# A change to a kernel

A Trainium2 kernel in Tile for eight cores. Each change is traced through the code before it is run; then its result is given, and at the end why.

## The inputs

From the reference program:

~~~python
kernel_name = 'mk_adaln_d1_jaxref_r4_cf4cc1'
~~~

The reference program's inputs, by name, type and shape, before any split over the cores:

~~~text
L0_attn_x: bfloat16 [4, 2048, 256]
L0_attn_Wq: bfloat16 [256, 256]
L0_attn_Wk: bfloat16 [256, 256]
L0_attn_Wv: bfloat16 [256, 256]
L0_attn_Wo: bfloat16 [256, 256]
L0_ffn_norm_gamma: bfloat16 [256]
L0_ffn_slot_norm_gamma: bfloat16 [256]
L0_ffn_slot_embeds: bfloat16 [8, 128, 256]
L0_ffn_w1: bfloat16 [8, 256, 1024]
L0_ffn_b1: bfloat16 [8, 1024]
L0_ffn_w2: bfloat16 [8, 1024, 256]
L0_ffn_b2: bfloat16 [8, 256]
L0_c: bfloat16 [4, 256]
L0_wmod: bfloat16 [256, 1536]
~~~

## The kernel

This version passes the check below. Parts that the changes do not touch are left out, as marked.

~~~python
import numpy as np
import ml_dtypes
import concourse.bass as bass
import concourse.tile as tile
from concourse import mybir
from concourse.libnrt import (
    PhysicalAddress,
    get_dma_mask_from_physical,
    logical_to_physical_core_id,
)
F32, F16, BF = mybir.dt.float32, mybir.dt.float16, mybir.dt.bfloat16
ACT, ALU, AX = mybir.ActivationFunctionType, mybir.AluOpType, mybir.AxisListType
S, D, H, NQ = 2048, 256, 16, 1024
NB = 8
NEG = -1.0e30
BIG = 3.0e38
def input_shard_spec():
    b = ("core_a", "core_b")
    return {
        "L0_attn_x": (b, None, None),
        "L0_c": (b, None),
        "L0_ffn_w1": ("hbm", None, None),
        "L0_ffn_b1": ("hbm", None),
        "L0_ffn_w2": ("hbm", None, None),
        "L0_ffn_b2": ("hbm", None),
    }
CH = [(0, 2), (2, 4), (4, 6), (6, 8)]
def _tables():
# ... lines 29 to 36 left out
    for p in range(2):
# ... lines 38 to 40 left out
        csk[p] = np.tile(np.concatenate([c, c, -s, s], 0), (4, 1))
# ... lines 42 to 45 left out
        csq[p] = np.tile(np.concatenate([c, c, -s, s], 0), (4, 1))
        po = np.arange(128)
        kt = np.where(po < 64, 2 * po + p, 2 * (po - 64) + 1 - p)
        mt[p] = np.tile(np.where(kt[None, :] <= (2 * r + p)[:, None], 0.0, NEG), (2, 1))
# ... lines 50 to 65 left out
        ident=np.eye(128).astype(np.float16), identb=np.eye(128).astype(bf),
# ... lines 67 to 84 left out
def kernel(tc, ins, outs):
    nc = tc.nc
    out = outs[0]
    pe, act, dve, pool, sp = nc.tensor, nc.scalar, nc.vector, nc.gpsimd, nc.sync
    T = {k: nc.inline_tensor(v, name="tab_" + k) for k, v in _tables().items()}
    pid = nc.partition_id()
# ... lines 91 to 94 left out
    with st:
        P1 = st.enter_context(tc.tile_pool(name="sb", bufs=1))
        RT = st.enter_context(tc.tile_pool(name="rot", bufs=2))
        PT = st.enter_context(tc.tile_pool(name="pt", bufs=5))
        PSS = st.enter_context(tc.tile_pool(name="pss", bufs=2, space=bass.MemoryType.PSUM))
        PSA = st.enter_context(tc.tile_pool(name="psa", bufs=1, space=bass.MemoryType.PSUM))
        PSM = st.enter_context(tc.tile_pool(name="psm", bufs=3, space=bass.MemoryType.PSUM))
        def sb(name, shape, dt, tag=None):
            return P1.tile(shape, dt, name=name, tag=tag or name)
        late = [None]
        def psm(dt=F32):
            if late[0] is not None:
                late[0] += 1
                if late[0] % 5 > 2:
                    r = PSS.tile([128, 2, 512], F32, name="s", tag="s")[:, 0, :]
                    return r if dt == F32 else r.bitcast(dt)
            return PSM.tile([128, 512 if dt == F32 else 1024], dt, name="m", tag="m")
        AV2 = PSA.tile([128, 2, 256], F32, name="av", tag="av")
        avn = [0]
        def psa():
            avn[0] += 1
            return AV2[:, avn[0] % 2, :]
        def pss():
            return PSS.tile([128, 2, 512], F32, name="s", tag="s")
        x = ins["L0_attn_x"]
        xv = x[0].rearrange("(j r two) d -> two r j d", r=64, two=2)
        X = sb("X", [128, 16, 256], BF, "X")
        def load_x(a, b):
            sp.dma_start(out=X[0:64, a:b, :], in_=xv[bass.ds(par, 1), :, a:b, :].squeeze(0))
            sp.dma_start(out=X[64:128, a:b, :], in_=xv[bass.ds(opar, 1), :, a:b, :].squeeze(0))
# ... lines 125 to 128 left out
        def load_w(n):
            act.dma_start(out=Wn[n][:], in_=ins["L0_attn_" + n].rearrange("(t p) i -> p t i", p=128))
        ident = sb("ident", [128, 128], F16)
        identb = sb("identb", [128, 128], BF)
        SUMM = sb("SUMM", [128, 128], F16)
# ... lines 134 to 141 left out
        load_w("Wq")
        def tab(name, shape, key, a, b, dt=F16, t=None, eng=sp):
            t = t or sb(name, shape, dt)
            eng.dma_start(out=t[:, a:b], in_=T[key][bass.ds(par, 1), :, a:b].squeeze(0))
            return t
        CSQ = tab("CSQ", [128, NQ], "csq", 0, 512)
        CSK = tab("CSK", [128, S], "csk", 0, 512)
        sp.dma_start(out=SUMM[:], in_=T["summ"][:, :])
        load_x(4, 8)
        sp.dma_start(out=onec[:], in_=T["onec"][:, :])
        MQ = tab("MQ", [128, 256], "mq", 0, 256, dt=BF)
        sp.dma_start(out=Wn["Wv"][:], in_=ins["L0_attn_Wv"].rearrange("(t p) i -> p t i", p=128))
        MT = tab("MT", [128, 128], "mt", 0, 128, dt=BF)
# ... lines 155 to 158 left out
        sp.dma_start(out=wmod[:, :, 512:1536], in_=wmv[:, :, 512:1536])
        sp.dma_start(out=Wn["Wo"][:], in_=ins["L0_attn_Wo"].rearrange("(t p) i -> p t i", p=128))
        xq = sb("xq", [128, NB, 256], BF)
        xqv = x[0].rearrange("(i n two) d -> two n i d", n=128, two=2)
        sp.dma_start(out=xq[:], in_=xqv[bass.ds(par, 1), :, :, :].squeeze(0))
        SE = sb("SE", [128, 8, 256], BF)
        se = ins["L0_ffn_slot_embeds"].rearrange("(two e) s d -> two s e d", two=2)
        sp.dma_start(out=SE[:, 0:4, :], in_=se[bass.ds(par, 1), :, :, :].squeeze(0))
        sp.dma_start(out=SE[:, 4:8, :], in_=se[bass.ds(opar, 1), :, :, :].squeeze(0))
        gam = sb("gam", [128, 256], BF)
        sp.dma_start(out=gam[:], in_=ins["L0_ffn_norm_gamma"][:].partition_broadcast(128))
        sgam = sb("sgam", [128, 2], BF)
        sp.dma_start(out=sgam[:], in_=ins["L0_ffn_slot_norm_gamma"].rearrange("(k p) -> p k", p=128))
        b1 = sb("b1", [128, 1024], BF)
        b2 = sb("b2", [128, 256], BF)
        SEL = sb("SEL", [128, 4, 128], BF)
# ... lines 175 to 181 left out
        NEGM = sb("NEGM", [128, 4, 4, 128], F16)
        pool.memset(NEGM[:, 0:2], 0.0)
        V = sb("V", [128, 16, 16, 32], BF, "V")
# ... lines 185 to 199 left out
        XN = sb("XN", [128, NB, 258], F16)
        pool.memset(XN[:, :, 256:257], 1.0)
        mones = sb("mones", [128, 128], F16)
        pool.memset(mones[:], -1.0)
        oneh = sb("oneh", [128, 1], F16)
        pool.memset(oneh[:], 1.0)
        RALL = sb("RALL", [128, 4, 32], F32)
# ... lines 207 to 245 left out
        GA, GB = mbc[:, 0, :], mbc[:, 3, :]
        WP = {}
# ... lines 248 to 262 left out
        WO = sb("WO", [128, 4, 256], F16)
        b1T = sb("b1T", [128, 8, 4], F32)
# ... lines 265 to 279 left out
        hT = sb("hT", [128, 2, S], F16, "hT")
        KT = sb("KT", [128, 4, S], F16, "KT")
        QE = [sb("QE", [128, 4, NQ], F16), sb("QO", [128, 4, NQ], F16)]
# ... lines 283 to 285 left out
        def bn_tiles(a, b):
            for t in range(a, b):
                b6 = RT.tile([128, 6], F32, name="b6")
                dve.bn_stats(b6[:], X[:, t, :])
                dve.bn_aggr(mv[:, t, :], b6[:])
        def rstd_tiles(a, b):
            act.activation(rstd[:, a:b], mv[:, a:b, 1], ACT.Ln, bias=epst[:, 0:1])
            act.activation(rstd[:, a:b], rstd[:, a:b], ACT.Exp, scale=-0.5)
        def xhat(ch):
            xl = RT.tile([128, 4, 256], F16, name="xl")
            for i in range(4):
                t = 4 * ch + i
                dve.tensor_scalar(xl[:, i, :], X[:, t, :], mv[:, t, 0:1], rstd[:, t:t + 1], op0=ALU.subtract, op1=ALU.mult)
            return xl
        def h_gen(ch, early):
# ... lines 301 to 306 left out
            else:
# ... lines 308 to 312 left out
                xl = RT.tile([128, 4, 256], F16, name="xl")
# ... lines 314 to 326 left out
        def rope_gen(jobs, early, on_act=False):
            pend = None
            def fin(t_, job):
                p2 = psm()
                pe.matmul(p2[:], SUMM[:], t_[:], start=True, stop=True)
                dst, bias = job[3], job[4]
                src = p2[:] if len(dst.shape) == 2 else p2[:].rearrange("p (g q) -> p g q", g=2)
                if early or on_act:
                    act.activation(dst, src, ACT.Identity, bias=bias)
                elif isinstance(bias, float):
                    dve.tensor_copy(dst, src)
                else:
                    dve.tensor_scalar(dst, src, bias, None, op0=ALU.add)
            for job in jobs:
# ... lines 341 to 345 left out
                t_ = RT.tile([128, 512], F16, name="rope", bufs=3)
# ... lines 347 to 362 left out
        def wsel(w, g):
            return lambda kc: w[:, kc, 4 * g:4 * g + 4].rearrange("p h x f -> p (h x f)")
        def k_jobs(ch):
            cs = slice(512 * ch, 512 * ch + 512)
            return [([(slice(0, 512), wsel(WP["Wk"], g))], lambda kc: hT[:, kc, cs], CSK[:, cs], KT[:, g, cs], onec[:, 0:1]) for g in range(4)]
        QB = {}
        def q_jobs(a):
            cs = slice(128 * a, 128 * a + 256)
            hv = hT[:].rearrange("p k (j n) -> p k j n", n=128)
            QB[a] = qb = RT.tile([128, 4, 256], F16, name="qb")
            return [([(slice(256 * u, 256 * u + 256), wsel(WP["Wq"], g + u)) for u in range(2)], lambda kc: hv[:, kc, 2 * a:2 * a + 4, 0:64],
                     CSQ[:, cs].unsqueeze(1).to_broadcast([128, 2, 256]), qb[:, g:g + 2, :], 0.0) for g in (0, 2)]
# ... lines 375 to 387 left out
        def neg_max(i, mx, off):
            dst = NEGM[:, i % 4].rearrange("p g (h r) -> p r h g", r=32)[:, 16]
            dve.tensor_scalar(dst, mx, -1.0, off, op0=ALU.mult, op1=ALU.add)
        def sampled_max(a, b):
            mp = RT.tile([128, 2, 4, 4], F32, name="mps")
# ... lines 393 to 405 left out
        def row_max(i, qb):
            mp = RT.tile([128, 4, 4, 4], F32, name="mp")
            nch = (256 * (i + 1) + 511) // 512
            for g in range(4):
                yield g, 0
                for hf in range(2):
                    for ch in range(nch):
                        w = min(512, 256 * (i + 1) - 512 * ch)
                        ps = pss()
                        for h2 in range(2):
                            if qb is None:
                                r0, n = 64 * h2, 64
                                q_ = QE[hf][r0:r0 + n, g, 128 * i:128 * i + 128]
                            else:
                                r0, n = 32 * (2 * h2 + hf), 32
                                q_ = qb[r0:r0 + n, g, 128 * (i % 2):128 * (i % 2) + 128]
                            pe.matmul(ps[:, h2, 0:w], q_, KT[r0:r0 + n, g, 512 * ch:512 * ch + w], start=True, stop=True)
                        if ch == nch - 1:
                            for h2 in range(2):
                                pe.matmul(ps[:, h2, w - 256:w], identb[:], MQ[:], start=False, stop=True, skip_group_check=True)
                        dve.tensor_reduce(mp[:, ch, hf:4:2, g], ps[:, :, 0:w], axis=AX.X, op=ALU.max)
            if nch > 1:
                mx = RT.tile([128, 4, 4], F32, name="mx")
                dve.tensor_reduce(mx[:], mp[:, 0:nch].rearrange("p c h g -> p h g c"), axis=AX.X, op=ALU.max)
                neg_max(i, mx[:], 0.0)
            else:
                neg_max(i, mp[:, 0], 0.0)
        def add_max(a, early, again=False):
            cs = slice(128 * a, 128 * a + 256)
            for g in range(4):
# ... lines 436 to 441 left out
                if not src:
                    qm = RT.tile([128, 256], F16, name="qm")
# ... lines 444 to 453 left out
        OT = sb("OT", [128, 4, NQ], F16, "OT")
# ... lines 455 to 457 left out
        def fill(budget):
# ... lines 459 to 462 left out
            while credit[0] > 0 and sum(steps) < 3:
# ... lines 464 to 475 left out
                except StopIteration:
                    fillers.remove(f)
        def run(gen):
            for _ in gen:
                pass
        def drain(n):
            norm_step(True)
            while len(fillers) > n:
                try:
                    next(fillers[0][0])
                except StopIteration:
                    fillers.pop(0)
        done = set()
        def add(*gens):
            def chain():
                for g in gens:
                    if isinstance(g, str):
                        done.add(g)
                    else:
                        yield from g
            fillers.append([chain(), clock[0]])
        def after(key):
            while key not in done:
                yield 0, 1
        def need(key):
            for f in list(fillers):
                if key in done:
                    return
                for _ in f[0]:
                    if key in done:
                        return
                fillers.remove(f)
        def normalise(av, g, a, b):
            nq = 128 * (b - a)
            t1 = RT.tile([128, 256], F32, name="t1", bufs=2)
# ... lines 511 to 516 left out
            t2 = RT.tile([128, 256], F16, name="t2", bufs=1)
# ... lines 518 to 522 left out
        norms = []
        def norm_step(all_=False):
            while norms:
                try:
                    next(norms[0])
                    if not all_:
                        return
                except StopIteration:
                    norms.pop(0)
# ... lines 532 to 547 left out
        def attend(g, a, b, budget):
            us = _units(a, b)
            st_ = [None, False]
            for u, segs in enumerate(us):
# ... lines 552 to 555 left out
                for hf in range(2):
# ... lines 557 to 566 left out
                    p_ = PT.tile([128, 2, 512], BF, name="p", tag="p")
# ... lines 568 to 575 left out
        x1 = sb("x1", [128, NB, 256], F32, "X")
        xnT = sb("xnT", [128, 2, NQ], F16)
# ... lines 578 to 580 left out
        def token_side(a, b):
            for i in range(a, b):
# ... lines 583 to 587 left out
                b6 = RT.tile([128, 6], F32, name="b6")
# ... lines 589 to 594 left out
            for t in range(a, b, 2):
                for i in (t, t + 1):
                    hh[i] = h2 = RT.tile([128, 256], F16, name="h2", bufs=4)
# ... lines 598 to 601 left out
                for i in (t, t + 1):
                    jk = RT.tile([128, 256], F32, name="jk")
# ... lines 604 to 621 left out
        snT = sb("snT", [128, 2, 1024], F16)
        def slot_side():
            sq_ = sb("sqs", [128, 8], F32)
            sn = sb("sn", [128, 8, 256], F16, "OUT")
            for e in range(8):
                jk = RT.tile([128, 256], F32, name="jk")
# ... lines 628 to 645 left out
        A = sb("A", [128, 8, 258], F32, "A")
        CT = sb("CT", [128, 8, NQ], F16, "CT")
        def dispatch(a, b, first):
            for es in ([4, 5, 6, 7], [0, 1, 2, 3]):
                yield from dispatch_half(a, b, first, es)
        LMX = sb("LMX", [128, NB, 2], F32)
        def slot_max(a, b, es, Mb):
            n = 128 * (b - a)
            k = 512 // n
            for e in range(es[0], es[-1] + 1, k):
                ps = psm()
                for u in range(k):
                    for kc in range(2):
                        pe.matmul(ps[:, n * u:n * u + n], snT[:, kc, 128 * (e + u):128 * (e + u) + 128], xnT[:, kc, 128 * a:128 * b], start=(kc == 0), stop=(kc == 1))
                dve.tensor_reduce(Mb[:, e:e + k], ps[:].rearrange("p (u n) -> p u n", u=k), axis=AX.X, op=ALU.max)
                yield 1024, 0
        def dispatch_half(a, b, first, es, share=True, premax=None):
            R = b - a
            e0 = es[0]
            hs = e0 // 4
            H = slice(e0, e0 + 4)
            Db = sb("Db", [128, 4, 512], F16, "hT")
            Mb = premax
            if Mb is None:
                Mb = RT.tile([128, 8], F32, name="Mb")
                yield from slot_max(a, b, es, Mb)
            mh = RT.tile([128, 4], F16, name="mh")
            dd = RT.tile([128, 4], F32, name="dd")
# ... lines 674 to 678 left out
            dgm = RT.tile([128, 4, 128], F16, name="dgm")
# ... lines 680 to 706 left out
        def combine_weights(a, b):
            mh = RT.tile([128, 2], F16, name="cmh")
            dg = RT.tile([128, 2, 128], F16, name="cdg")
            dve.tensor_tensor(mh[:], LMX[:, a:b, 0], LMX[:, a:b, 1], op=ALU.max)
            dve.tensor_tensor(dg[:], ident[:].unsqueeze(1).to_broadcast([128, 2, 128]), mh[:].unsqueeze(2).to_broadcast([128, 2, 128]), op=ALU.mult)
            yield 0, 1
            dg_ = dg[:].rearrange("p i t -> p (i t)").unsqueeze(1).to_broadcast([128, 2, 256])
            for e in range(0, 8, 2):
                ps = psm()
                for u in range(2):
                    for kc in range(2):
                        pe.matmul(ps[:, 256 * u:256 * u + 256], snT[:, kc, 128 * (e + u):128 * (e + u) + 128], xnT[:, kc, 128 * a:128 * b], start=(u == 0 and kc == 0), stop=True, skip_group_check=True)
                pe.matmul(ps[:].rearrange("p (u t) -> p u t", u=2), mones[:], dg_, start=False, stop=True, skip_group_check=True)
                act.activation(CT[:, e:e + 2, 128 * a:128 * b], ps[:].rearrange("p (u t) -> p u t", u=2), ACT.Exp)
                yield 1536, 0
        groups = [list(range(8))]
        Ap = sb("Ap", [128, 4, 258], F32)
        EP = sb("EP", [128, 4, 256], BF)
        gat = nc.dram_tensor("gat", [4, 4, 2, 128, 2, 256], BF, kind="Internal")
        cc = st.enter_context(tc.collective(replica_groups=groups, shared_outs=[Ap[:], EP[:], gat[:, :, :, :, :, :]], sems=6))
        EN = mybir.EngineType
        M46 = sb("M46", [128, 8], F32)
        M68 = sb("M68", [128, 8], F32)
        E_HI, E_LO = [4, 5, 6, 7], [0, 1, 2, 3]
        def ffn(k):
            if k == 0:
                yield from token_side(0, 4)
                yield from dispatch(0, 4, True)
            else:
                yield from token_side(4, 6)
                yield from slot_max(4, 6, E_HI, M46)
                yield from slot_max(4, 6, E_LO, M46)
        combined = []
        def combine(tiles):
            for a in tiles:
                while cready[0] < a + 2 and not stop[0]:
                    yield 0, 1
                if stop[0]:
                    return
                yield from combine_weights(a, a + 2)
                combined.append(a)
        stop = [False]
        cready = [0]
        def startup():
# ... lines 751 to 777 left out
            return h1
        def q_all(a, on_act=False):
            yield from rope_gen(q_jobs(a), False, on_act)
            yield 0, 1
            yield from max_all(a)
        def max_all(a):
            yield from sampled_max(a, a + 2)
            yield 0, 1
            yield from add_max(a, False)
        with tc.manual_schedule(engines={EN.PE, EN.DVE, EN.Activation}):
            h1 = startup()
        with tc.manual_schedule(engines={EN.PE, EN.DVE}):
            done.update("k0%d" % g for g in range(4))
            done.add("v0")
            def tokens(ch, h, on_act=False):
                jobs = k_jobs(ch)
                seq = [h, q_all(2 * ch, on_act), "q%d" % ch]
                for g in range(4):
                    seq += [rope_gen(jobs[g:g + 1], False, on_act), "k%d%d" % (ch, g)]
                    if g == 0:
                        seq += [v_gen(ch, on_act), "v%d" % ch]
                return seq
# ... lines 800 to 831 left out
            okt = RT.tile([128, 258], F32, name="jk", tag="jk")[:, 0:128]
            okt2 = RT.tile([128, 258], F32, name="jk", tag="jk")[:, 0:128]
            last = token_side(6, 8)
            late[0] = 0
            def early():
                for g in rest:
                    yield from g
                for a in (0,):
                    if a not in combined:
                        combined.append(a)
                        yield from combine_weights(a, a + 2)
            side = early()
            def step(n):
                for _ in range(n):
                    next(side, None)
# ... lines 847 to 859 left out
            run(last)
            run(side)
        bad = nc.values_load(flag[:], min_val=0, max_val=1, skip_runtime_bounds_check_because="comparison result is 0 or 1")
        with tc.If(bad != 0):
            late[0] = None
            for i in range(NB):
                run(row_max(i, None))
# ... lines 867 to 880 left out
        W1 = sb("W1", [128, 4, 2, 1024], BF, "KT")
        W2 = sb("W2", [128, 4, 8, 256], BF, "V")
        for e in range(4):
            sp.dma_start(out=W1[:, e], in_=ins["L0_ffn_w1"][e].rearrange("(k p) h -> p k h", p=128))
            sp.dma_start(out=W2[:, e], in_=ins["L0_ffn_w2"][e].rearrange("(k p) d -> p k d", p=128))
        late[0] = None
        def token_logits(t, es):
            ps = pss()
            for u in range(2):
                for kc in range(2):
                    pe.matmul(ps[:, u, :], xnT[:, kc, 128 * (t + u):128 * (t + u) + 128], snT[:, kc, 128 * es[0]:128 * es[0] + 512], start=(kc == 0), stop=True, skip_group_check=True)
            return ps
        def row_maxima(t, es, ps):
            dve.tensor_reduce(LMX[:, t:t + 2, es[0] // 4], ps[:], axis=AX.X, op=ALU.max)
        def diag(mh):
            dgm = RT.tile([128, 4, 128], F16, name="dgm")
            dve.tensor_tensor(dgm[:], ident[:].unsqueeze(1).to_broadcast([128, 4, 128]), mh[:].unsqueeze(2).to_broadcast([128, 4, 128]), op=ALU.mult)
            return dgm
        def weights_of(es, ss, dgm):
            Db = sb("Db", [128, 4, 512], F16, "hT")
            for x_ in range(2):
                for u in range(2):
                    pe.matmul(ss[x_][:, u, :], mones[:], dgm[:].rearrange("p e s -> p (e s)"), start=False, stop=True, skip_group_check=True)
                act.activation(Db[:, 2 * x_:2 * x_ + 2, :], ss[x_][:], ACT.Exp)
            return Db
        def sums(e, Db):
            ps = psm()
            for i in range(4):
                pe.matmul(ps[:, 0:257], Db[:, i, 128 * (e % 4):128 * (e % 4) + 128], XN[:, 4 + i, 0:257], start=(i == 0), stop=(i == 3))
            return ps
        HI, LO = slice(4, 8), slice(0, 4)
        man = tc.manual_schedule(engines={EN.PE, EN.DVE, EN.Activation})
        man.__enter__()
        s4 = token_logits(4, E_HI)
        row_maxima(4, E_HI, s4)
        run(slot_max(6, 8, E_HI, M68))
        s6 = token_logits(6, E_HI)
        mh = RT.tile([128, 4], F16, name="mh")
        dd = RT.tile([128, 2, 4], F32, name="dd2")
        dve.tensor_tensor(M46[:, HI], M46[:, HI], A[:, HI, 257], op=ALU.max)
        dve.tensor_tensor(mh[:], M46[:, HI], M68[:, HI], op=ALU.max)
        dve.tensor_tensor(dd[:, 0], A[:, HI, 257], mh[:], op=ALU.subtract)
        act.activation(dd[:, 0], dd[:, 0], ACT.Exp)
        dgm = diag(mh)
        row_maxima(6, E_HI, s6)
        dve.tensor_copy(A[:, HI, 257], mh[:])
        Db = weights_of(E_HI, (s4, s6), dgm)
        run(slot_max(6, 8, E_LO, M68))
        dve.tensor_tensor(M46[:, LO], M46[:, LO], A[:, LO, 257], op=ALU.max)
        dve.tensor_tensor(M46[:, LO], M46[:, LO], M68[:, LO], op=ALU.max)
        for e in E_HI:
            ps = sums(e, Db)
            dve.scalar_tensor_tensor(A[:, e, 0:257], A[:, e, 0:257], dd[:, 0, e - 4:e - 3], ps[:, 0:257], op0=ALU.mult, op1=ALU.add)
        man.__exit__(None, None, None)
        def send(arm, to, dst, src, sem):
            ph = logical_to_physical_core_id(to, arm.node_id_4, trn_type="TRN2")
            pa = PhysicalAddress.from_phys(ph)
            mask = get_dma_mask_from_physical(arm.pa.phys, ph)
            cc.remote_dma(dst, src, remote_sem=sem, pid=pa.pnc, routing_id=pa.rid, dma_engine_mask=mask)
            return bin(mask).count("1")
        for arm in tc.SwitchCoreId([mybir.EngineType.Pool]):
            n_inc = send(arm, arm.logical ^ 1, Ap[:], A[:, 4:8, :], cc.sems[0])
        man = tc.manual_schedule(engines={EN.PE, EN.DVE, EN.Activation})
        man.__enter__()
        s4 = token_logits(4, E_LO)
        s6 = token_logits(6, E_LO)
        row_maxima(4, E_LO, s4)
        row_maxima(6, E_LO, s6)
        if 2 not in combined:
            run(combine_weights(2, 4))
        pden = psa()
        rden = sb("rden", [128, NB], F32)
        def totals(a, b):
            for i in range(a, b):
                for e in range(8):
                    pe.matmul(pden[:, i:i + 1], CT[:, e, 128 * i:128 * i + 128], oneh[:], start=(i == a and e == 0), stop=True, skip_group_check=True)
        totals(0, 4)
        cc.wait_inc(cc.sems[0], n_inc, acquire=[Ap[:]])
        mh = RT.tile([128, 4], F16, name="mh")
        dd = RT.tile([128, 2, 4], F32, name="dd2")
        dve.tensor_tensor(mh[:], M46[:, LO], Ap[:, :, 257], op=ALU.max)
        dgm = diag(mh)
        dve.tensor_tensor(dd[:, 0], A[:, LO, 257], mh[:], op=ALU.subtract)
        dve.tensor_tensor(dd[:, 1], Ap[:, :, 257], mh[:], op=ALU.subtract)
        act.activation(dd[:], dd[:], ACT.Exp)
        Db = weights_of(E_LO, (s4, s6), dgm)
        cw = combine_weights(4, 6)
        next(cw)
        next(cw)
        for e in E_LO:
            pool.tensor_scalar(A[:, e, 0:257], A[:, e, 0:257], dd[:, 0, e:e + 1], 0.0, op0=ALU.mult, op1=ALU.add)
            dve.scalar_tensor_tensor(A[:, e, 0:257], Ap[:, e, 0:257], dd[:, 1, e:e + 1], A[:, e, 0:257], op0=ALU.mult, op1=ALU.add)
        slT = sb("slT", [128, 2, 4, 128], F16, "CSQ")
        EO = sb("EO", [128, 4, 256], BF, "CSK")
        gTs = {}
        sls = []
        rec = RT.tile([128, 4], F32, name="rec")
        last = combine_weights(6, 8)
        def finish(e):
            sl = RT.tile([128, 256], F16, name="sl", bufs=4)
            dve.tensor_scalar(sl[:], A[:, e, 0:256], rec[:, e:e + 1], None, op0=ALU.mult)
            sls.append(sl)
        for e in E_LO:
            ps = sums(e, Db)
            dve.tensor_tensor(A[:, e, 0:257], A[:, e, 0:257], ps[:, 0:257], op=ALU.add)
            dve.reciprocal(rec[:, e:e + 1], A[:, e, 256:257])
            if e:
                finish(e - 1)
        finish(3)
        next(last)
        run(cw)
        totals(4, 6)
        dve.reciprocal(rden[:, 0:6], pden[:, 0:6])
        def slots(e):
            pt = psm(F16)
            for kc in range(2):
                pe.transpose(pt[:, 128 * kc:128 * kc + 128], sls[e][:, 128 * kc:128 * kc + 128], ident[:])
            dve.tensor_copy(slT[:, :, e, :], pt[:, 0:256].rearrange("p (k s) -> p k s", k=2))
        def hidden(e):
            gTs[e] = gT = sb("gT", [128, 8, 128], BF, ("Wk4", "Wq4")[e % 2])
            ps = pss()
            pv = ps[:].rearrange("p a (t s) -> p (a t) s", s=128)
            for t in range(8):
                for kc in range(2):
                    pe.matmul(pv[:, t, :], W1[:, e, kc, 128 * t:128 * t + 128], slT[:, kc, e, :], start=(kc == 0), stop=(kc == 1))
            for t in range(8):
                act.activation(gT[:, t, :], pv[:, t, :], ACT.Gelu, bias=b1T[:, t, e:e + 1])
        def project(e):
            po = psa()
            pe.matmul(po[:, 0:256], SEL[:, e, :], b2[:], start=True, stop=False)
            for t in range(8):
                pe.matmul(po[:, 0:256], gTs[e][:, t, :], W2[:, e, t, :], start=False, stop=(t == 7))
            dve.tensor_tensor(EO[:, e, :], po[:, 0:256], GB, op=ALU.mult)
        for e in range(4):
            next(last)
            slots(e)
        run(last)
        acc = []
        def own(es):
            for e in es:
                for i in range(NB):
                    if e == 0 and i < 4:
                        acc.append(psm() if i < 3 else pss()[:, 0, :])
                    pe.matmul(acc[i % 4][:, 256 * (i // 4):256 * (i // 4) + 256], CT[:, e, 128 * i:128 * i + 128], EO[:, e, :], start=(e == 0 and i < 4), stop=False, skip_group_check=True)
        hidden(0)
        for e in range(1, 4):
            hidden(e)
            if e == 1:
                totals(6, 8)
                dve.reciprocal(rden[:, 6:8], pden[:, 6:8])
            project(e - 1)
        own([0, 1])
        project(3)
        own([2])
        man.__exit__(None, None, None)
        for arm in tc.SwitchCoreId([mybir.EngineType.Pool]):
            n_inc = send(arm, arm.logical ^ 1, EP[:], EO[:], cc.sems[1])
        OUT = sb("OUT", [128, NB, 256], BF, "OUT")
        ov = out.rearrange("b (i n two) d -> b two n i d", n=128, two=2)
        ET = mybir.EngineType
        with tc.manual_schedule(engines={EN.PE}):
            own([3])
            cc.wait_inc(cc.sems[1], n_inc, acquire=[EP[:]])
            for i in range(NB):
                ps = acc[i % 4][:, 256 * (i // 4):256 * (i // 4) + 256]
                for e in range(4):
                    pe.matmul(ps, CT[:, 4 + e, 128 * i:128 * i + 128], EP[:, e, :], start=False, stop=(e == 3), skip_group_check=True)
                dve.scalar_tensor_tensor(OUT[:, i, :], ps, rden[:, i:i + 1], x1[:, i, :], op0=ALU.mult, op1=ALU.add)
        for arm in tc.SwitchCoreId([ET.Pool, ET.SP, ET.Activation]):
            r = arm.logical % 8
            for pc in range(4):
                sl2 = slice(2 * pc, 2 * pc + 2)
                if r == 0:
                    tot = 0
                    for k in range(1, 8):
                        ph = logical_to_physical_core_id(arm.logical + k, arm.node_id_4, trn_type="TRN2")
                        tot += bin(get_dma_mask_from_physical(ph, arm.pa.phys)).count("1")
                    cc.wait_inc(cc.sems[2 + pc], tot, acquire=[gat[pc]])
                    sp.dma_start(out=ov[0, 0, :, sl2, :], in_=OUT[:, sl2, :])
                    act.dma_start(out=ov[0, 1, :, sl2, :], in_=gat[pc, 0, :, :, 1, :].rearrange("i n d -> n i d"))
                    for k in (1, 2, 3):
                        (act if k == 2 else sp).dma_start(out=out[k, 512 * pc:512 * pc + 512, :].rearrange("(p x) d -> p (x d)", x=4), in_=gat[pc, k].rearrange("i (q n) two d -> (i q) (n two d)", n=2))
                else:
                    send(arm, arm.logical - r, gat[pc, r // 2, :, :, r % 2, :].rearrange("i n d -> n i d"), OUT[:, sl2, :], cc.sems[2 + pc])
~~~

## The check

Each version is built for the chip and then run in the instruction-level simulator with its race detector on. The run must end, and the outputs must be finite and agree with the reference within bounds. A version can fail by a data race, a semaphore race, a deadlock, NaN or inf, wrong values, a read of memory that it has not written, or a refusal by the build. The simulator fills memory that was never written with NaN and refuses most reads of bytes that still belong to an earlier tile. Tile gives a tile its slot at its first write; tiles of one tag take their slots in the order in which the code first writes them, while other ready work may be reordered; a deadlock over slots is found when the kernel is built.

## Change 1, to the kernel above

~~~diff
--- before.py
+++ after.py
@@ -859,8 +859,193 @@
             step(2)
             run(last)
             run(side)
+        def tail():
+            W1 = KT[:].bitcast(BF).rearrange("p g (k h) -> p g k h", k=2)
+            W2 = V[:].rearrange("p a b c -> p (a b c)").rearrange("p (e k d) -> p e k d", e=4, k=8)
+            for e in range(4):
+                sp.dma_start(out=W1[:, e], in_=ins["L0_ffn_w1"][e].rearrange("(k p) h -> p k h", p=128))
+                sp.dma_start(out=W2[:, e], in_=ins["L0_ffn_w2"][e].rearrange("(k p) d -> p k d", p=128))
+            late[0] = None
+            def token_logits(t, es):
+                ps = pss()
+                for u in range(2):
+                    for kc in range(2):
+                        pe.matmul(ps[:, u, :], xnT[:, kc, 128 * (t + u):128 * (t + u) + 128], snT[:, kc, 128 * es[0]:128 * es[0] + 512], start=(kc == 0), stop=True, skip_group_check=True)
+                return ps
+            def row_maxima(t, es, ps):
+                dve.tensor_reduce(LMX[:, t:t + 2, es[0] // 4], ps[:], axis=AX.X, op=ALU.max)
+            def diag(mh):
+                dgm = RT.tile([128, 4, 128], F16, name="dgm")
+                dve.tensor_tensor(dgm[:], ident[:].unsqueeze(1).to_broadcast([128, 4, 128]), mh[:].unsqueeze(2).to_broadcast([128, 4, 128]), op=ALU.mult)
+                return dgm
+            def weights_of(es, ss, dgm):
+                Db = sb("Db", [128, 4, 512], F16, "hT")
+                for x_ in range(2):
+                    for u in range(2):
+                        pe.matmul(ss[x_][:, u, :], mones[:], dgm[:].rearrange("p e s -> p (e s)"), start=False, stop=True, skip_group_check=True)
+                    act.activation(Db[:, 2 * x_:2 * x_ + 2, :], ss[x_][:], ACT.Exp)
+                return Db
+            def sums(e, Db):
+                ps = psm()
+                for i in range(4):
+                    pe.matmul(ps[:, 0:257], Db[:, i, 128 * (e % 4):128 * (e % 4) + 128], XN[:, 4 + i, 0:257], start=(i == 0), stop=(i == 3))
+                return ps
+            HI, LO = slice(4, 8), slice(0, 4)
+            man = tc.manual_schedule(engines={EN.PE, EN.DVE, EN.Activation})
+            man.__enter__()
+            s4 = token_logits(4, E_HI)
+            row_maxima(4, E_HI, s4)
+            run(slot_max(6, 8, E_HI, M68))
+            s6 = token_logits(6, E_HI)
+            mh = RT.tile([128, 4], F16, name="mh")
+            dd = RT.tile([128, 2, 4], F32, name="dd2")
+            dve.tensor_tensor(M46[:, HI], M46[:, HI], A[:, HI, 257], op=ALU.max)
+            dve.tensor_tensor(mh[:], M46[:, HI], M68[:, HI], op=ALU.max)
+            dve.tensor_tensor(dd[:, 0], A[:, HI, 257], mh[:], op=ALU.subtract)
+            act.activation(dd[:, 0], dd[:, 0], ACT.Exp)
+            dgm = diag(mh)
+            row_maxima(6, E_HI, s6)
+            dve.tensor_copy(A[:, HI, 257], mh[:])
+            Db = weights_of(E_HI, (s4, s6), dgm)
+            run(slot_max(6, 8, E_LO, M68))
+            dve.tensor_tensor(M46[:, LO], M46[:, LO], A[:, LO, 257], op=ALU.max)
+            dve.tensor_tensor(M46[:, LO], M46[:, LO], M68[:, LO], op=ALU.max)
+            for e in E_HI:
+                ps = sums(e, Db)
+                dve.scalar_tensor_tensor(A[:, e, 0:257], A[:, e, 0:257], dd[:, 0, e - 4:e - 3], ps[:, 0:257], op0=ALU.mult, op1=ALU.add)
+            man.__exit__(None, None, None)
+            def send(arm, to, dst, src, sem):
+                ph = logical_to_physical_core_id(to, arm.node_id_4, trn_type="TRN2")
+                pa = PhysicalAddress.from_phys(ph)
+                mask = get_dma_mask_from_physical(arm.pa.phys, ph)
+                cc.remote_dma(dst, src, remote_sem=sem, pid=pa.pnc, routing_id=pa.rid, dma_engine_mask=mask)
+                return bin(mask).count("1")
+            for arm in tc.SwitchCoreId([mybir.EngineType.Pool]):
+                n_inc = send(arm, arm.logical ^ 1, Ap[:], A[:, 4:8, :], cc.sems[0])
+            man = tc.manual_schedule(engines={EN.PE, EN.DVE, EN.Activation})
+            man.__enter__()
+            s4 = token_logits(4, E_LO)
+            s6 = token_logits(6, E_LO)
+            row_maxima(4, E_LO, s4)
+            row_maxima(6, E_LO, s6)
+            if 2 not in combined:
+                run(combine_weights(2, 4))
+            pden = psa()
+            rden = sb("rden", [128, NB], F32)
+            def totals(a, b):
+                for i in range(a, b):
+                    for e in range(8):
+                        pe.matmul(pden[:, i:i + 1], CT[:, e, 128 * i:128 * i + 128], oneh[:], start=(i == a and e == 0), stop=True, skip_group_check=True)
+            totals(0, 4)
+            cc.wait_inc(cc.sems[0], n_inc, acquire=[Ap[:]])
+            mh = RT.tile([128, 4], F16, name="mh")
+            dd = RT.tile([128, 2, 4], F32, name="dd2")
+            dve.tensor_tensor(mh[:], M46[:, LO], Ap[:, :, 257], op=ALU.max)
+            dgm = diag(mh)
+            dve.tensor_tensor(dd[:, 0], A[:, LO, 257], mh[:], op=ALU.subtract)
+            dve.tensor_tensor(dd[:, 1], Ap[:, :, 257], mh[:], op=ALU.subtract)
+            act.activation(dd[:], dd[:], ACT.Exp)
+            Db = weights_of(E_LO, (s4, s6), dgm)
+            cw = combine_weights(4, 6)
+            next(cw)
+            next(cw)
+            for e in E_LO:
+                pool.tensor_scalar(A[:, e, 0:257], A[:, e, 0:257], dd[:, 0, e:e + 1], 0.0, op0=ALU.mult, op1=ALU.add)
+                dve.scalar_tensor_tensor(A[:, e, 0:257], Ap[:, e, 0:257], dd[:, 1, e:e + 1], A[:, e, 0:257], op0=ALU.mult, op1=ALU.add)
+            slT = sb("slT", [128, 2, 4, 128], F16, "CSQ")
+            EO = sb("EO", [128, 4, 256], BF, "CSK")
+            gTs = {}
+            sls = []
+            rec = RT.tile([128, 4], F32, name="rec")
+            last = combine_weights(6, 8)
+            def finish(e):
+                sl = RT.tile([128, 256], F16, name="sl", bufs=4)
+                dve.tensor_scalar(sl[:], A[:, e, 0:256], rec[:, e:e + 1], None, op0=ALU.mult)
+                sls.append(sl)
+            for e in E_LO:
+                ps = sums(e, Db)
+                dve.tensor_tensor(A[:, e, 0:257], A[:, e, 0:257], ps[:, 0:257], op=ALU.add)
+                dve.reciprocal(rec[:, e:e + 1], A[:, e, 256:257])
+                if e:
+                    finish(e - 1)
+            finish(3)
+            next(last)
+            run(cw)
+            totals(4, 6)
+            dve.reciprocal(rden[:, 0:6], pden[:, 0:6])
+            def slots(e):
+                pt = psm(F16)
+                for kc in range(2):
+                    pe.transpose(pt[:, 128 * kc:128 * kc + 128], sls[e][:, 128 * kc:128 * kc + 128], ident[:])
+                dve.tensor_copy(slT[:, :, e, :], pt[:, 0:256].rearrange("p (k s) -> p k s", k=2))
+            def hidden(e):
+                gTs[e] = gT = sb("gT", [128, 8, 128], BF, ("Wk4", "Wq4")[e % 2])
+                ps = pss()
+                pv = ps[:].rearrange("p a (t s) -> p (a t) s", s=128)
+                for t in range(8):
+                    for kc in range(2):
+                        pe.matmul(pv[:, t, :], W1[:, e, kc, 128 * t:128 * t + 128], slT[:, kc, e, :], start=(kc == 0), stop=(kc == 1))
+                for t in range(8):
+                    act.activation(gT[:, t, :], pv[:, t, :], ACT.Gelu, bias=b1T[:, t, e:e + 1])
+            def project(e):
+                po = psa()
+                pe.matmul(po[:, 0:256], SEL[:, e, :], b2[:], start=True, stop=False)
+                for t in range(8):
+                    pe.matmul(po[:, 0:256], gTs[e][:, t, :], W2[:, e, t, :], start=False, stop=(t == 7))
+                dve.tensor_tensor(EO[:, e, :], po[:, 0:256], GB, op=ALU.mult)
+            for e in range(4):
+                next(last)
+                slots(e)
+            run(last)
+            acc = []
+            def own(es):
+                for e in es:
+                    for i in range(NB):
+                        if e == 0 and i < 4:
+                            acc.append(psm() if i < 3 else pss()[:, 0, :])
+                        pe.matmul(acc[i % 4][:, 256 * (i // 4):256 * (i // 4) + 256], CT[:, e, 128 * i:128 * i + 128], EO[:, e, :], start=(e == 0 and i < 4), stop=False, skip_group_check=True)
+            hidden(0)
+            for e in range(1, 4):
+                hidden(e)
+                if e == 1:
+                    totals(6, 8)
+                    dve.reciprocal(rden[:, 6:8], pden[:, 6:8])
+                project(e - 1)
+            own([0, 1])
+            project(3)
+            own([2])
+            man.__exit__(None, None, None)
+            for arm in tc.SwitchCoreId([mybir.EngineType.Pool]):
+                n_inc = send(arm, arm.logical ^ 1, EP[:], EO[:], cc.sems[1])
+            OUT = sb("OUT", [128, NB, 256], BF, "OUT")
+            ov = out.rearrange("b (i n two) d -> b two n i d", n=128, two=2)
+            ET = mybir.EngineType
+            with tc.manual_schedule(engines={EN.PE}):
+                own([3])
+                cc.wait_inc(cc.sems[1], n_inc, acquire=[EP[:]])
+                for i in range(NB):
+                    ps = acc[i % 4][:, 256 * (i // 4):256 * (i // 4) + 256]
+                    for e in range(4):
+                        pe.matmul(ps, CT[:, 4 + e, 128 * i:128 * i + 128], EP[:, e, :], start=False, stop=(e == 3), skip_group_check=True)
+                    dve.scalar_tensor_tensor(OUT[:, i, :], ps, rden[:, i:i + 1], x1[:, i, :], op0=ALU.mult, op1=ALU.add)
+            for arm in tc.SwitchCoreId([ET.Pool, ET.SP, ET.Activation]):
+                r = arm.logical % 8
+                for pc in range(4):
+                    sl2 = slice(2 * pc, 2 * pc + 2)
+                    if r == 0:
+                        tot = 0
+                        for k in range(1, 8):
+                            ph = logical_to_physical_core_id(arm.logical + k, arm.node_id_4, trn_type="TRN2")
+                            tot += bin(get_dma_mask_from_physical(ph, arm.pa.phys)).count("1")
+                        cc.wait_inc(cc.sems[2 + pc], tot, acquire=[gat[pc]])
+                        sp.dma_start(out=ov[0, 0, :, sl2, :], in_=OUT[:, sl2, :])
+                        act.dma_start(out=ov[0, 1, :, sl2, :], in_=gat[pc, 0, :, :, 1, :].rearrange("i n d -> n i d"))
+                        for k in (1, 2, 3):
+                            (act if k == 2 else sp).dma_start(out=out[k, 512 * pc:512 * pc + 512, :].rearrange("(p x) d -> p (x d)", x=4), in_=gat[pc, k].rearrange("i (q n) two d -> (i q) (n two d)", n=2))
+                    else:
+                        send(arm, arm.logical - r, gat[pc, r // 2, :, :, r % 2, :].rearrange("i n d -> n i d"), OUT[:, sl2, :], cc.sems[2 + pc])
         bad = nc.values_load(flag[:], min_val=0, max_val=1, skip_runtime_bounds_check_because="comparison result is 0 or 1")
-        with tc.If(bad != 0):
+        with tc.If(bad != 0, preferred_fallthrough_block=False) as arm_:
             late[0] = None
             for i in range(NB):
                 run(row_max(i, None))
@@ -878,187 +1063,6 @@
             for a in combined:
                 run(combine_weights(a, a + 2))
             late[0] = 0
-        W1 = sb("W1", [128, 4, 2, 1024], BF, "KT")
-        W2 = sb("W2", [128, 4, 8, 256], BF, "V")
-        for e in range(4):
-            sp.dma_start(out=W1[:, e], in_=ins["L0_ffn_w1"][e].rearrange("(k p) h -> p k h", p=128))
-            sp.dma_start(out=W2[:, e], in_=ins["L0_ffn_w2"][e].rearrange("(k p) d -> p k d", p=128))
-        late[0] = None
-        def token_logits(t, es):
-            ps = pss()
-            for u in range(2):
-                for kc in range(2):
-                    pe.matmul(ps[:, u, :], xnT[:, kc, 128 * (t + u):128 * (t + u) + 128], snT[:, kc, 128 * es[0]:128 * es[0] + 512], start=(kc == 0), stop=True, skip_group_check=True)
-            return ps
-        def row_maxima(t, es, ps):
-            dve.tensor_reduce(LMX[:, t:t + 2, es[0] // 4], ps[:], axis=AX.X, op=ALU.max)
-        def diag(mh):
-            dgm = RT.tile([128, 4, 128], F16, name="dgm")
-            dve.tensor_tensor(dgm[:], ident[:].unsqueeze(1).to_broadcast([128, 4, 128]), mh[:].unsqueeze(2).to_broadcast([128, 4, 128]), op=ALU.mult)
-            return dgm
-        def weights_of(es, ss, dgm):
-            Db = sb("Db", [128, 4, 512], F16, "hT")
-            for x_ in range(2):
-                for u in range(2):
-                    pe.matmul(ss[x_][:, u, :], mones[:], dgm[:].rearrange("p e s -> p (e s)"), start=False, stop=True, skip_group_check=True)
-                act.activation(Db[:, 2 * x_:2 * x_ + 2, :], ss[x_][:], ACT.Exp)
-            return Db
-        def sums(e, Db):
-            ps = psm()
-            for i in range(4):
-                pe.matmul(ps[:, 0:257], Db[:, i, 128 * (e % 4):128 * (e % 4) + 128], XN[:, 4 + i, 0:257], start=(i == 0), stop=(i == 3))
-            return ps
-        HI, LO = slice(4, 8), slice(0, 4)
-        man = tc.manual_schedule(engines={EN.PE, EN.DVE, EN.Activation})
-        man.__enter__()
-        s4 = token_logits(4, E_HI)
-        row_maxima(4, E_HI, s4)
-        run(slot_max(6, 8, E_HI, M68))
-        s6 = token_logits(6, E_HI)
-        mh = RT.tile([128, 4], F16, name="mh")
-        dd = RT.tile([128, 2, 4], F32, name="dd2")
-        dve.tensor_tensor(M46[:, HI], M46[:, HI], A[:, HI, 257], op=ALU.max)
-        dve.tensor_tensor(mh[:], M46[:, HI], M68[:, HI], op=ALU.max)
-        dve.tensor_tensor(dd[:, 0], A[:, HI, 257], mh[:], op=ALU.subtract)
-        act.activation(dd[:, 0], dd[:, 0], ACT.Exp)
-        dgm = diag(mh)
-        row_maxima(6, E_HI, s6)
-        dve.tensor_copy(A[:, HI, 257], mh[:])
-        Db = weights_of(E_HI, (s4, s6), dgm)
-        run(slot_max(6, 8, E_LO, M68))
-        dve.tensor_tensor(M46[:, LO], M46[:, LO], A[:, LO, 257], op=ALU.max)
-        dve.tensor_tensor(M46[:, LO], M46[:, LO], M68[:, LO], op=ALU.max)
-        for e in E_HI:
-            ps = sums(e, Db)
-            dve.scalar_tensor_tensor(A[:, e, 0:257], A[:, e, 0:257], dd[:, 0, e - 4:e - 3], ps[:, 0:257], op0=ALU.mult, op1=ALU.add)
-        man.__exit__(None, None, None)
-        def send(arm, to, dst, src, sem):
-            ph = logical_to_physical_core_id(to, arm.node_id_4, trn_type="TRN2")
-            pa = PhysicalAddress.from_phys(ph)
-            mask = get_dma_mask_from_physical(arm.pa.phys, ph)
-            cc.remote_dma(dst, src, remote_sem=sem, pid=pa.pnc, routing_id=pa.rid, dma_engine_mask=mask)
-            return bin(mask).count("1")
-        for arm in tc.SwitchCoreId([mybir.EngineType.Pool]):
-            n_inc = send(arm, arm.logical ^ 1, Ap[:], A[:, 4:8, :], cc.sems[0])
-        man = tc.manual_schedule(engines={EN.PE, EN.DVE, EN.Activation})
-        man.__enter__()
-        s4 = token_logits(4, E_LO)
-        s6 = token_logits(6, E_LO)
-        row_maxima(4, E_LO, s4)
-        row_maxima(6, E_LO, s6)
-        if 2 not in combined:
-            run(combine_weights(2, 4))
-        pden = psa()
-        rden = sb("rden", [128, NB], F32)
-        def totals(a, b):
-            for i in range(a, b):
-                for e in range(8):
-                    pe.matmul(pden[:, i:i + 1], CT[:, e, 128 * i:128 * i + 128], oneh[:], start=(i == a and e == 0), stop=True, skip_group_check=True)
-        totals(0, 4)
-        cc.wait_inc(cc.sems[0], n_inc, acquire=[Ap[:]])
-        mh = RT.tile([128, 4], F16, name="mh")
-        dd = RT.tile([128, 2, 4], F32, name="dd2")
-        dve.tensor_tensor(mh[:], M46[:, LO], Ap[:, :, 257], op=ALU.max)
-        dgm = diag(mh)
-        dve.tensor_tensor(dd[:, 0], A[:, LO, 257], mh[:], op=ALU.subtract)
-        dve.tensor_tensor(dd[:, 1], Ap[:, :, 257], mh[:], op=ALU.subtract)
-        act.activation(dd[:], dd[:], ACT.Exp)
-        Db = weights_of(E_LO, (s4, s6), dgm)
-        cw = combine_weights(4, 6)
-        next(cw)
-        next(cw)
-        for e in E_LO:
-            pool.tensor_scalar(A[:, e, 0:257], A[:, e, 0:257], dd[:, 0, e:e + 1], 0.0, op0=ALU.mult, op1=ALU.add)
-            dve.scalar_tensor_tensor(A[:, e, 0:257], Ap[:, e, 0:257], dd[:, 1, e:e + 1], A[:, e, 0:257], op0=ALU.mult, op1=ALU.add)
-        slT = sb("slT", [128, 2, 4, 128], F16, "CSQ")
-        EO = sb("EO", [128, 4, 256], BF, "CSK")
-        gTs = {}
-        sls = []
-        rec = RT.tile([128, 4], F32, name="rec")
-        last = combine_weights(6, 8)
-        def finish(e):
-            sl = RT.tile([128, 256], F16, name="sl", bufs=4)
-            dve.tensor_scalar(sl[:], A[:, e, 0:256], rec[:, e:e + 1], None, op0=ALU.mult)
-            sls.append(sl)
-        for e in E_LO:
-            ps = sums(e, Db)
-            dve.tensor_tensor(A[:, e, 0:257], A[:, e, 0:257], ps[:, 0:257], op=ALU.add)
-            dve.reciprocal(rec[:, e:e + 1], A[:, e, 256:257])
-            if e:
-                finish(e - 1)
-        finish(3)
-        next(last)
-        run(cw)
-        totals(4, 6)
-        dve.reciprocal(rden[:, 0:6], pden[:, 0:6])
-        def slots(e):
-            pt = psm(F16)
-            for kc in range(2):
-                pe.transpose(pt[:, 128 * kc:128 * kc + 128], sls[e][:, 128 * kc:128 * kc + 128], ident[:])
-            dve.tensor_copy(slT[:, :, e, :], pt[:, 0:256].rearrange("p (k s) -> p k s", k=2))
-        def hidden(e):
-            gTs[e] = gT = sb("gT", [128, 8, 128], BF, ("Wk4", "Wq4")[e % 2])
-            ps = pss()
-            pv = ps[:].rearrange("p a (t s) -> p (a t) s", s=128)
-            for t in range(8):
-                for kc in range(2):
-                    pe.matmul(pv[:, t, :], W1[:, e, kc, 128 * t:128 * t + 128], slT[:, kc, e, :], start=(kc == 0), stop=(kc == 1))
-            for t in range(8):
-                act.activation(gT[:, t, :], pv[:, t, :], ACT.Gelu, bias=b1T[:, t, e:e + 1])
-        def project(e):
-            po = psa()
-            pe.matmul(po[:, 0:256], SEL[:, e, :], b2[:], start=True, stop=False)
-            for t in range(8):
-                pe.matmul(po[:, 0:256], gTs[e][:, t, :], W2[:, e, t, :], start=False, stop=(t == 7))
-            dve.tensor_tensor(EO[:, e, :], po[:, 0:256], GB, op=ALU.mult)
-        for e in range(4):
-            next(last)
-            slots(e)
-        run(last)
-        acc = []
-        def own(es):
-            for e in es:
-                for i in range(NB):
-                    if e == 0 and i < 4:
-                        acc.append(psm() if i < 3 else pss()[:, 0, :])
-                    pe.matmul(acc[i % 4][:, 256 * (i // 4):256 * (i // 4) + 256], CT[:, e, 128 * i:128 * i + 128], EO[:, e, :], start=(e == 0 and i < 4), stop=False, skip_group_check=True)
-        hidden(0)
-        for e in range(1, 4):
-            hidden(e)
-            if e == 1:
-                totals(6, 8)
-                dve.reciprocal(rden[:, 6:8], pden[:, 6:8])
-            project(e - 1)
-        own([0, 1])
-        project(3)
-        own([2])
-        man.__exit__(None, None, None)
-        for arm in tc.SwitchCoreId([mybir.EngineType.Pool]):
-            n_inc = send(arm, arm.logical ^ 1, EP[:], EO[:], cc.sems[1])
-        OUT = sb("OUT", [128, NB, 256], BF, "OUT")
-        ov = out.rearrange("b (i n two) d -> b two n i d", n=128, two=2)
-        ET = mybir.EngineType
-        with tc.manual_schedule(engines={EN.PE}):
-            own([3])
-            cc.wait_inc(cc.sems[1], n_inc, acquire=[EP[:]])
-            for i in range(NB):
-                ps = acc[i % 4][:, 256 * (i // 4):256 * (i // 4) + 256]
-                for e in range(4):
-                    pe.matmul(ps, CT[:, 4 + e, 128 * i:128 * i + 128], EP[:, e, :], start=False, stop=(e == 3), skip_group_check=True)
-                dve.scalar_tensor_tensor(OUT[:, i, :], ps, rden[:, i:i + 1], x1[:, i, :], op0=ALU.mult, op1=ALU.add)
-        for arm in tc.SwitchCoreId([ET.Pool, ET.SP, ET.Activation]):
-            r = arm.logical % 8
-            for pc in range(4):
-                sl2 = slice(2 * pc, 2 * pc + 2)
-                if r == 0:
-                    tot = 0
-                    for k in range(1, 8):
-                        ph = logical_to_physical_core_id(arm.logical + k, arm.node_id_4, trn_type="TRN2")
-                        tot += bin(get_dma_mask_from_physical(ph, arm.pa.phys)).count("1")
-                    cc.wait_inc(cc.sems[2 + pc], tot, acquire=[gat[pc]])
-                    sp.dma_start(out=ov[0, 0, :, sl2, :], in_=OUT[:, sl2, :])
-                    act.dma_start(out=ov[0, 1, :, sl2, :], in_=gat[pc, 0, :, :, 1, :].rearrange("i n d -> n i d"))
-                    for k in (1, 2, 3):
-                        (act if k == 2 else sp).dma_start(out=out[k, 512 * pc:512 * pc + 512, :].rearrange("(p x) d -> p (x d)", x=4), in_=gat[pc, k].rearrange("i (q n) two d -> (i q) (n two d)", n=2))
-                else:
-                    send(arm, arm.logical - r, gat[pc, r // 2, :, :, r % 2, :].rearrange("i n d -> n i d"), OUT[:, sl2, :], cc.sems[2 + pc])
+            tail()
+        with arm_.Else():
+            tail()
~~~

### Trace

1. Diff, in order.
 - Everything from `W1 = sb(...)` to the last `send(...)` moves into `def tail()`, placed before `bad = nc.values_load(...)`.
 - `W1` and `W2` stop being new tiles of tags "KT" and "V". They become views: `KT[:].bitcast(BF).rearrange(...)` and `V[:].rearrange(...)`.
 - `tc.If(bad != 0)` gains `preferred_fallthrough_block=False` and `as arm_`.
 - The If body ends in `tail()`, and `arm_.Else()` holds a second `tail()`.
 - Touched through the two traces: tags hT, CSQ, CSK, Wk4, Wq4, OUT, rden, the RT tags, all PSUM pools, `cc.sems[0..5]`, `Ap`, `EP`, `gat`, `A`, `M46`, `M68`.

2. View sizes. KT is `[128, 4, S]` F16: 4·2048·2 = 16384 bytes per partition. W1 was `[4, 2, 1024]` BF: 16384 bytes. Splitting the 2048 of each g into k=2, h=1024 gives W1[p, e, k, h], so `W1[:, e, kc, 128*t:...]` indexes as before. V is 16·16·32 = 8192 BF elements; `(e k d)` with 4·8·256 is also 8192. Both element widths are 2 bytes, so the bitcast changes no shape. The last trip, e=3, t=7, kc=1, reads h 896..1023 of g=3, inside the row.

3. Are the new views written before they are read? The loop `for e in range(4): sp.dma_start(out=W1[:, e], ...)` writes all 4·2·1024, and the W2 loop all 4·8·256. These come first in `tail`, and `hidden(e)` and `project(e)` read later through the same tiles, so ordinary tile dependencies carry the semaphores. One view is written and read under one tile, so no earlier-owner question arises.

4. WAR on KT and V. In the If arm, `row_max(i, None)` reads `KT[r0:r0 + n, g, ...]`, and the fallback's attention lines are partly omitted. The DMA into W1 follows them in program order on the same KT tile, which gives a tracked dependency. In the Else arm the last readers lie before the branch. Formerly the new tile "KT" waited for KT's release; now the access history takes that place. No later user of the old KT or V appears in `tail`.

5. Does Python state traced by the first `tail()` spoil the second? `late[0] = None` is set inside `tail`, so `psm()` takes PSM both times even though the If arm sets `late[0] = 0` just before. `combined` is only read: `if 2 not in combined` does not append, so each arm traces the same choice. `cw`, `last`, `acc`, `sls`, `gTs`, `man` and `n_inc` are locals of `tail`, built anew per call. The outer `last = token_side(6, 8)` is not captured, since `tail` assigns its own. The helpers `combine_weights` and `slot_max` create new generators.

6. `avn` is the one counter that carries on. Each `tail` calls `psa()` once for `pden` and four times in `project`: five calls, an odd number, so the second trace has the halves swapped. With pden in half h, project 0 uses 1-h, project 1 uses h, project 2 uses 1-h, project 3 uses h. Project 1 overwrites pden's columns, but `dve.reciprocal(rden[:, 6:8], pden[:, 6:8])` was issued before project 0. AV2 is 2·256·4 = 2048 bytes, one bank, so each `start=True` clears the bits of both halves. By then pden is consumed, and each project's accumulation ends before the next starts. Swapping halves therefore changes nothing.

7. PSUM slots over two arms. `acc` holds three "m" tiles (PSM bufs=3) plus one "s" tile. In one arm nothing asks PSM for a fourth after `own([0, 1])`; `project` uses AV2. Their last reads are the eight `dve.scalar_tensor_tensor(OUT...)`, inside the same arm. The Else trace then starts with `token_logits` on "s" and `slot_max` on "m", after those releases in trace order. Only one of the two arms runs, and the first arm's tiles are made and last read inside it, so they likely hold no slot against the second.

8. SBUF tags re-used in the branch: could a new tile wait on an old one that only the outer block can release? "hT": the fallback can make a `Db` tile through dispatch; those are made and last read inside the arm. The hT tile itself has its readers in k/q jobs before the branch. CSQ and CSK are read by the rope jobs before the branch; Wk4 and Wq4 by name match the projections, whose lines are partly omitted. "OUT" was `sn` in `slot_side`, also before. The two tiles which the fallback does read from outside, KT and V, are exactly those no longer re-allocated. Lines 867 to 880 of the fallback are left out, so this closes for the printed readers only.

9. M68 is created outside by `sb("M68", ...)`, but its printed first write is `run(slot_max(6, 8, E_HI, M68))`, now inside the If arm, with another write in Else. Does Else read unwritten bytes at run time? HI is filled at e=4..7 (n=256, k=2: e=4, 6), and LO at e=0, 2, each before its `tensor_tensor` read. On either path all eight columns are written first. The slot has its own tag with bufs=1, so no other tile shares it.

10. Semaphores. Each arm sends to `arm.logical ^ 1` on `cc.sems[0]` and `[1]` once and waits once with the same `n_inc`; at run time exactly one arm runs per core. If the pair takes different arms, the sender still writes the same `Ap` and `EP` addresses, since these are `shared_outs` made before the branch, and adds the same count. For core 0, `cc.wait_inc(cc.sems[2 + pc], tot, ...)` sums seven senders, each sending once per pc. No increment is doubled. Whether the builder counts the second traced wait on top of the first is not shown. Waits already occur inside alternative `SwitchCoreId` arms, which suggests alternatives are supported but does not prove it for If/Else.

11. The send of `Ap` data leaves from `A[:, 4:8, :]`, last written by the E_HI loop in the same arm. `EP` is read after `wait_inc(... acquire=[EP[:]])`, and `gat[pc]` after its own acquire. Removing the join after the If removes only the join; the producers of x1, XN, CT, snT and xnT still precede the branch or rerun in the If arm before `tail()`.

12. Operand legality: no new kind of engine operand. `pool.tensor_scalar` stays in SBUF. PSUM goes through DVE and ACT only. The bf16 views feed matmul with bf16 slices (`slT` is F16, as before). SBUF does not grow for W1 and W2.

13. Weighing. No certain fault follows from the printed lines. The riskiest new access is the W1/W2 DMA into live KT and V, closed by working on the same tiles through views. The remaining risk is the build: two traces of collective waits, `SwitchCoreId` and `manual_schedule` nested in a conditional, where a slot deadlock or a refusal could arise. The forecast is a pass, with moderate confidence.

Verdict before the run: it passes the check (chance of passing: 58 in 100).

### Result

The version passed the check.

## Why change 1 passed

A near version deadlocked:

~~~text
concourse.bass_interp.DeadlockException: Deadlock detected!
Tile W1_6975 (needed by I-6977, InstDMACopy from kernel.py::866) is waiting for a slot of tag 'KT' of pool 'sb' (bufs=1); all of that tag's slots are held by KT_237.
Tile W2_6976 (needed by I-6978, InstDMACopy from kernel.py::867) is waiting for a slot of tag 'V' of pool 'sb' (bufs=1); all of that tag's slots are held by V_181.
If the tiles on a line above must be live at the same time, raise bufs= for their tag or give some of them another tag.
Core 0, ins I-7820, InstMatmult from kernel.py::987 deadlocked waiting for instruction I-6977, InstDMACopy from kernel.py::866 to complete in instruction I-7820
[cut]
~~~

From that version to this one:

~~~diff
--- before.py
+++ after.py
@@ -861,6 +861,6 @@
             run(side)
         def tail():
-            W1 = sb("W1", [128, 4, 2, 1024], BF, "KT")
-            W2 = sb("W2", [128, 4, 8, 256], BF, "V")
+            W1 = KT[:].bitcast(BF).rearrange("p g (k h) -> p g k h", k=2)
+            W2 = V[:].rearrange("p a b c -> p (a b c)").rearrange("p (e k d) -> p e k d", e=4, k=8)
             for e in range(4):
                 sp.dma_start(out=W1[:, e], in_=ins["L0_ffn_w1"][e].rearrange("(k p) h -> p k h", p=128))
~~~

The easiest place to break was W1 and W2 once they moved into the arms. The kernel before the change made them new tiles of tags "KT" and "V" after the If, where nothing held the slots any longer. In the arm, `row_max(i, None)` reads `KT` inside the same If, ahead of `tail()`.

The near version kept `W1 = sb("W1", [128, 4, 2, 1024], BF, "KT")` there. Its message says that W1 and W2 wait for slots of 'KT' and 'V', held by KT_237 and V_181, with bufs=1, and that a matmul then waits for the W1 copy I-6977. Likely an outer tile accessed inside an arm is released only outside the conditional, which cannot end before the arm's own load. The message names the holders but not that point, and V's read in the arm is not printed.

`W1 = KT[:].bitcast(BF).rearrange(...)` and its V twin ask for no slot. The loads become writes to the held tiles, ordered after earlier reads by access history. The sizes match: 16384 bytes per partition each, in 2-byte elements.

The deciding rule, that a tag's only slot (bufs=1) must be released before the tag's next tile can take it, comes from the message. The waits in both arms are sound, because `cc.wait_inc` only declares a count and a dependent inside an arm waits for that arm's count.

On a chip. No chip run of this version is shown, and a pass in the simulator leaves that open.

The trace in hindsight. The forecast was right. Step 4 decided it: the new tile's wait for KT's release gives way to access history on KT. Step 8 is false in "The two tiles which the fallback does read from outside, KT and V": printed `row_max` also reads `QE`, `identb` and `MQ`, and V's read is not printed, only likely from the message. Steps 8 and 11 rest partly on left-out fallback lines, and step 8's Db through dispatch is a guess. Step 11 is also false in placing every producer of `CT` ahead of `tail()`: `combine_weights(4, 6)` and `combine_weights(6, 8)` write its columns 512 to 1023 inside `tail`.

The counts in steps 2, 6, 9 and 10 recount correctly: 16384 bytes, five `psa()` calls, eight M68 columns, seven senders. The pass settles the doubts of steps 10 and 13 for the checker: two traced waits, the nested `SwitchCoreId` and `manual_schedule`, and the slots of the remaining tags.

To carry over. When code that takes a tag's only slot moves into an If arm, check whether that slot's earlier tile is also accessed in an arm; a view of the held tile needs no slot, and serves if it fits in that tile, is written before it is read, and nothing reads the tile's old contents later.
